# A change to a kernel

A Trainium2 kernel in raw Bass. Each change is traced through the code before it is run; then its result is given, and at the end why.

## The inputs

From the reference program:

~~~python
kernel_name = 'mk_recurrent_d1_jaxref_r8_604d7a'
~~~

The reference program's inputs, by name, type and shape:

~~~text
L0_attn_x: float32 [4, 1024, 128]
L0_attn_ln1_w: float32 [6, 128]
L0_attn_ln1_b: float32 [6, 128]
L0_attn_wq: float32 [6, 128, 128]
L0_attn_wk: float32 [6, 128, 128]
L0_attn_wv: float32 [6, 128, 128]
L0_attn_wo: float32 [6, 128, 128]
L0_attn_bo: float32 [6, 128]
L0_attn_ln2_w: float32 [6, 128]
L0_attn_ln2_b: float32 [6, 128]
L0_attn_w1: float32 [6, 128, 512]
L0_attn_w2: float32 [6, 512, 128]
L0_ffn_router_w: float32 [8, 128]
L0_ffn_router_b: float32 [8]
L0_ffn_expert_w: float32 [8, 128, 128]
L0_ffn_expert_b: float32 [8, 128]
~~~

## The kernel

This version passes the check below. Parts that the changes do not touch are left out, as marked.

~~~python
from contextlib import ExitStack
import concourse.bass as bass
from concourse import mybir
ALU = mybir.AluOpType
ACT = mybir.ActivationFunctionType
AX_X = mybir.AxisListType.X
F32 = mybir.dt.float32
F32R = mybir.dt.float32r
I32 = mybir.dt.int32
EPS = 1e-5
SLOPE = 0.01
def build_program(nc, x_in, ln_params, wq, wk, wv, wo, bo, w1, w2, router_wT, router_b, expert_wT, expert_b, out):
    NBATCH, T, D = x_in.shape
    L = wq.shape[0]
    FF = w1.shape[2]
    E = router_wT.shape[1]
    H = 8
    DH = D // H
    P = 128
    NT = T // P
    HALF = T // 2
    NC = FF // P
    NF = 2 * NC
    assert NBATCH == 4 and D == P and NT == 8 and NC == 4 and E == 8
    with ExitStack() as ctx:
        def sb(name, shape, dt=F32):
            return ctx.enter_context(nc.sbuf_tensor(name, shape, dt))
        def ps(name, shape):
            return ctx.enter_context(nc.psum_tensor(name, shape, F32))
        def sem(name):
            return ctx.enter_context(nc.semaphore(name))
        psT = ps("psT", [P, T])
        psM = ps("psM", [P, T])
        psY = ps("psY", [P, HALF])
        psS = ps("psS", [P, HALF])
        psH = ps("psH", [P, 2, HALF])
        xraw = sb("xraw", [P, NBATCH, T])
        X = sb("X", [P, NBATCH, T])
        gate = sb("gate", [P, NBATCH, T])
# ... lines 40 to 52 left out
        ident = sb("ident", [P, P])
        head_mask = sb("head_mask", [P, P])
        ones = sb("ones", [P, P])
        eighth = sb("eighth", [1, P])
        minus_half = sb("minus_half", [P, NT])
# ... lines 58 to 61 left out
        negmean = sb("negmean", [P, 2, NT])
        veps = sb("veps", [P, 2, NT])
        rstd = sb("rstd", [P, 2, NT])
        shift = sb("shift", [P, 2, NT])
        xh1 = sb("xh1", [P, 2, T])
        xnT = sb("xnT", [P, T])
# ... lines 68 to 85 left out
        xn2_hi = sb("xn2_hi", [P, T], F32R)
        xn2_lo = sb("xn2_lo", [P, T], F32R)
        hsl = sb("hsl", [P, 2, HALF])
        hid = sb("hid", [P, NC, HALF])
        ewn = sb("ewn", [P, E, D])
        ew_hi = sb("ew_hi", [P, E, D], F32R)
        ew_lo = sb("ew_lo", [P, E, D], F32R)
        rwT = sb("rwT", [P, E])
        rb_bc = sb("rb_bc", [P, E])
        eb_diag = sb("eb_diag", [NT * E, NT, D])
        lg = sb("lg", [P, NT, E])
        lmax = sb("lmax", [P, NT])
        eq = sb("eq", [P, NT, E])
        lmax2 = sb("lmax2", [P, NT])
        pick = sb("pick", [P, NT, E])
        le = sb("le", [P, NT, E])
        lsum = sb("lsum", [P, NT])
        lrec = sb("lrec", [P, NT])
        pickT = sb("pickT", [NT * E, P])
        ebuf = sb("ebuf", [P, 2, E, D])
        S = {}
        def sig(name):
            if name not in S:
                S[name] = sem(name)
            return S[name]
        def wait(eng, name, value):
            if isinstance(value, int) and value <= 0:
                return
            eng.wait_ge(sig(name), value)
        def tile(a, t):
            return a[:, t * P:(t + 1) * P]
        def by_head(a):
            return a.rearrange("p (g d) -> p g d", d=DH)
        def over_head(a):
            return a.unsqueeze(2).broadcast_to([P, NT * H, DH])
        def xb(a, b, lo=0, n=T):
            if isinstance(b, int):
                return a[:, b, lo:lo + n]
            return a[:, :, :].rearrange("p b t -> p (b t)")[:, bass.ds(b * T + lo, n)]
        def of_layer(a, l, lo, n):
            flat = a[:, :, :, :].rearrange("p l c d -> p (l c d)") if len(a.shape) == 4 \
                else a[:, :, :].rearrange("p l d -> p (l d)")
            w = flat.shape[1] // L
            if isinstance(l, int):
                return flat[:, l * w + lo:l * w + lo + n]
            return flat[:, bass.ds(l * w + lo, n)]
        def param(k, l):
            if isinstance(l, int):
                return lnp[:, k, l:l + 1]
            return lnp[:, k, bass.ds(l, 1)]
        def batches(eng, body):
            body(0)
            with eng.Fori(1, NBATCH) as b:
                body(b)
        def slots(eng, slot):
            for j in range(4):
                slot(0, j)
            with eng.Fori(1, L) as l:
                for j in range(4):
                    slot(l, j)
            for j in range(2):
                slot(L, j)
        def items(l, j):
            def there(lag):
                if isinstance(l, int):
                    n = 4 * l + j - lag
                    return 0 <= n < 4 * L
                return True
            return (there(0), l), (there(1), l if j >= 1 else l - 1), (there(2), l if j >= 2 else l - 1)
        def norm1_next(l, j):
            n = 4 * l + j
            return not isinstance(n, int) or n + 1 < 4 * L
        block = ctx.enter_context(nc.Block())
        @block.sync
        def _(sp):
            for b in range(NBATCH):
                sp.dma_start(xraw[:, b, :], x_in[b].rearrange("(p t) d -> p (t d)", p=P)) \
                    .then_inc(sig("x_loaded"), 16)
                if b == 0:
                    sp.dma_start(rb_bc[:, :], router_b.rearrange("(a e) -> a e", a=1).broadcast_to([P, E])) \
                        .then_inc(sig("router_loaded"), 16)
                    sp.dma_start(ewn[:, :, :], expert_wT) \
                        .then_inc(sig("expert_loaded"), 16)
            for l in range(L):
                sp.dma_start(wk_all[:, l, :], wk[l]).then_inc(sig("attn_loaded"), 16)
                sp.dma_start(wq_all[:, l, :], wq[l]).then_inc(sig("attn_loaded"), 16)
                sp.dma_start(wv_all[:, l, :], wv[l]).then_inc(sig("attn_loaded"), 16)
                sp.dma_start(wo_all[:, l, :], wo[l]).then_inc(sig("attn_loaded"), 16)
                sp.dma_start(w1_all[:, l, :], w1[l]).then_inc(sig("ffn_loaded"), 16)
                sp.dma_start(w2_all[:, l, :, :], w2[l].rearrange("(p c) d -> p c d", c=NC)) \
                    .then_inc(sig("ffn_loaded"), 16)
            for b in range(NBATCH):
                sp.wait_ge(sig("out_ready"), b + 1)
                sp.dma_start(out[b].rearrange("(p t) d -> p (t d)", p=P), xraw[:, b, :]) \
                    .then_inc(sig("stored"), 16)
            sp.wait_ge(sig("stored"), 16 * NBATCH)
        @block.tensor
        def _(pe):
            def transposes(dst, src):
                for t in range(NT):
                    last = nc.tensor.transpose(tile(dst, t), tile(src, t), ident[:, :])
                return last
            def split_product(dst, hi_w, lo_w, hi_x, lo_x):
                nc.tensor.matmul(dst, hi_w, hi_x, start=True, stop=False)
                nc.tensor.matmul(dst, lo_w, hi_x, start=False, stop=False)
                return nc.tensor.matmul(dst, hi_w, lo_x, start=False, stop=True)
            pe.wait_ge(sig("const_ready"), 5)
            def expert_batch(b):
                wait(pe, "xh0_ready", b + 1)
                wait(pe, "xn0T_ready", b)
                transposes(psT, xh1[:, 0, :]).then_inc(sig("t0_done"), 1)
                wait(pe, "xn0T_ready", b + 1)
                pe.wait_ge(sig("router_loaded"), 32)
                wait(pe, "z_ready", b)
                for t in range(NT):
                    last = nc.tensor.matmul(psS[:, t * E:(t + 1) * E], tile(xnT, t), rwT[:, :],
                                            start=True, stop=True)
                last.then_inc(sig("logits_done"), 1)
                wait(pe, "xn0_split", b + 1)
                pe.wait_ge(sig("ew_split"), 1)
                for t in range(NT):
                    for h in range(2):
                        wait(pe, "picked", 2 * NT * b + 2 * t + h - 1 if t else 2 * NT * b)
                        last = split_product(psM[:, h * HALF:(h + 1) * HALF], tile(xn2_hi, t), tile(xn2_lo, t),
                                             ew_hi[:, 4 * h:4 * h + 4, :], ew_lo[:, 4 * h:4 * h + 4, :])
                        last.then_inc(sig("experts_done"), 1)
                pe.wait_ge(sig("const_ready"), 5)
                wait(pe, "pick_ready", b + 1)
                nc.tensor.transpose(psY[0:NT * E, 0:P], pick[:, :, :].rearrange("p t e -> p (t e)"), ident[:, :]) \
                    .then_inc(sig("pickT_done"), 1)
                wait(pe, "pickT_ready", b + 1)
                pe.wait_ge(sig("eb_loaded"), 16 * NT)
                for h in range(2):
                    for t in range(4):
                        last = nc.tensor.matmul(psH[:, h, t * P:(t + 1) * P], pickT[:, :],
                                                eb_diag[:, 4 * h + t, :], start=True, stop=True)
                last.then_inc(sig("ebias_done"), 1)
            batches(pe, expert_batch)
            def w1_step(f, i):
                half, c = i // NC, i % NC
                if c == 0:
                    wait(pe, "xn2_lo_ready", 2 * f + half + 1)
                wait(pe, "hid_ready", NF * f + i - 1)
                cols = slice(half * HALF, (half + 1) * HALF)
                split_product(psH[:, i % 2, :], w1_hi[:, c, :], w1_lo[:, c, :], xn2_hi[:, cols], xn2_lo[:, cols]) \
                    .then_inc(sig("h_done"), 1)
# ... lines 232 to 241 left out
            def slot(l, j):
# ... lines 243 to 317 left out
                if norm1_next(l, j):
                    wait(pe, "xh1_ready", NT * (n + 2))
                    wait(pe, "qsmT_ready", n + 1)
                    wait(pe, "xn2_ready", n)
                    transposes(psT, xh1[:, (j + 1) % 2, :]).then_inc(sig("t1_done"), 1)
                ffn_step(9)
            wait(pe, "ffn_loaded", 16 * 2 * L)
            wait(pe, "attn_loaded", 16 * 4 * L)
            wait(pe, "param_loaded", 16 * 2)
            wait(pe, "ones_ready", 1)
            wait(pe, "z_ready", NBATCH)
            wait(pe, "xh1_ready", NT)
            transposes(psT, xh1[:, 0, :]).then_inc(sig("t1_done"), 1)
            slots(pe, slot)
        @block.scalar
        def _(act):
            act.dma_start(rwT[:, :], router_wT).then_inc(sig("router_loaded"), 16)
            act.dma_start(lnp[:, :, :], ln_params).then_inc(sig("param_loaded"), 16)
            act.dma_start(bo_row[:, :, :], bo.rearrange("l (a d) -> a l d", a=1)).then_inc(sig("param_loaded"), 16)
            act.wait_ge(sig("expert_loaded"), 16)
            nc.scalar.activation(ew_hi[:, :, :], ewn[:, :, :], ACT.Copy) \
                .then_inc(sig("ew_hi_ready"), 1)
            def router_batch(b):
                wait(act, "t0_done", b + 1)
                nc.scalar.activation(xnT[:, :], psT[:, :], ACT.Copy).then_inc(sig("xn0T_ready"), 1)
                nc.scalar.activation(xb(X, b), xh1[:, 0, :], ACT.Copy).then_inc(sig("x0_ready"), 1)
                wait(act, "lsub_ready", b + 1)
                nc.scalar.activation(le[:, :, :], lg[:, :, :], ACT.Exp).then_inc(sig("lexp_ready"), 1)
            batches(act, router_batch)
            def gate_batch(b):
                wait(act, "z_ready", b + 1)
                nc.scalar.activation(xb(gate, b), xb(gate, b), ACT.Silu).then_inc(sig("gate_ready"), 1)
            batches(act, gate_batch)
            def slot(l, j):
                (attn, _), (norm2, lm), (ffn, _) = items(l, j)
                n = 4 * l + j
                f = n - 2
                def slope(i):
                    if ffn:
                        wait(act, "h_done", NF * f + i + 1)
                        nc.scalar.activation(hsl[:, i % 2, :], psH[:, i % 2, :], ACT.Copy, scale=SLOPE) \
                            .then_inc(sig("hsl_ready"), 1)
                def normalise(norm, tiles):
                    if not (norm2, norm1_next(l, j))[norm == 0]:
                        return
                    if tiles.start == 0 and norm == 0:
                        wait(act, "ln1_shift", n + 2)
                        wait(act, "g_done", n)
                    elif tiles.start == 0:
                        wait(act, "ln2_shift", n)
                        wait(act, "t2_done", n - 1)
                    dst = xh1[:, (j + 1) % 2, :] if norm == 0 else xh2
                    batch = (j + 1) % 4 if norm == 0 else (j - 1) % 4
                    for t in tiles:
                        nc.scalar.activation(tile(dst, t), xb(X, batch, t * P, P), ACT.Identity,
                                             bias=shift[:, norm, t:t + 1], scale=rstd[:, norm, t:t + 1]) \
                            .then_inc(sig(("xh1_ready", "xh2_ready")[norm]), 1)
# ... lines 375 to 406 left out
                if norm2:
                    wait(act, "t2_done", n)
                    wait(act, "xn2_lo_ready", 2 * (n - 1))
                    if j == 1:
                        wait(act, "ln2_staged", l + 1)
                    nc.scalar.activation(xn2[:, :], psT[:, :], ACT.Identity, bias=lns[:, 3:4], scale=lns[:, 2:3]) \
                        .then_inc(sig("xn2_ready"), 1)
                normalise(0, range(4, 8))
            wait(act, "ln1_shift", 1)
            for t in range(NT):
                nc.scalar.activation(tile(xh1[:, 0, :], t), xb(X, 0, t * P, P), ACT.Identity,
                                     bias=shift[:, 0, t:t + 1], scale=rstd[:, 0, t:t + 1]) \
# ... lines 419 to 421 left out
        def _(dve):
            def tile_statistics(norm, name, src, tiles=range(NT)):
                for t in tiles:
                    last = nc.vector.bn_stats(st[:, norm, t, :], src(t))
                last.then_inc(sig(name + "_st"), 1)
            def token_statistics(norm, name, st_count, count):
                wait(dve, name + "_st", st_count)
                nc.vector.tensor_tensor(negmean[:, norm, :], st[:, norm, :, 1], st[:, norm, :, 4], ALU.add)
                nc.vector.tensor_tensor(sdiff[:, norm, :], st[:, norm, :, 1], st[:, norm, :, 4], ALU.subtract)
                nc.vector.tensor_tensor(sdev[:, norm, :], st[:, norm, :, 2], st[:, norm, :, 5], ALU.add) \
                    .then_inc(sig(name + "_sum"), 1)
                wait(dve, name + "_sum", count)
                nc.vector.tensor_tensor(sdiff[:, norm, :], sdiff[:, norm, :], sdiff[:, norm, :], ALU.mult)
                nc.vector.tensor_scalar(negmean[:, norm, :], negmean[:, norm, :], -0.5, None, ALU.mult)
                nc.vector.tensor_scalar(sdev[:, norm, :], sdev[:, norm, :], 1.0 / D, EPS, ALU.mult, ALU.add) \
                    .then_inc(sig(name + "_sq"), 1)
                wait(dve, name + "_sq", count)
                nc.vector.scalar_tensor_tensor(veps[:, norm, :], sdiff[:, norm, :], 0.25, sdev[:, norm, :],
                                               ALU.mult, ALU.add).then_inc(sig(name + "_var"), 1)
            dve.wait_ge(sig("ew_hi_ready"), 1)
            nc.vector.tensor_tensor(ew_lo[:, :, :], ewn[:, :, :], ew_hi[:, :, :].bitcast(F32), ALU.subtract) \
                .then_inc(sig("ew_split"), 1)
            nc.vector.memset(ones[:, :], 1.0)
            nc.vector.memset(eighth[:, :], 1.0 / H).then_inc(sig("ones_ready"), 1)
            dve.wait_ge(sig("ones_ready"), 1)
            dve.wait_ge(sig("mask_ready"), 1)
            dve.wait_ge(sig("rank_ready"), E)
            dve.wait_ge(sig("x_loaded"), 16 * NBATCH)
            dve.wait_ge(sig("router_loaded"), 32)
            def expert_batch(b):
                tile_statistics(0, "n0", lambda t: xb(xraw, b, t * P, P))
                token_statistics(0, "n0", b + 1, b + 1)
                wait(dve, "n0_rstd", b + 1)
                wait(dve, "t0_done", b)
                wait(dve, "x0_ready", b)
                for t in range(NT):
                    last = nc.vector.tensor_scalar(tile(xh1[:, 0, :], t), xb(xraw, b, t * P, P),
                                                   negmean[:, 0, t:t + 1], rstd[:, 0, t:t + 1],
                                                   ALU.add, ALU.mult)
                last.then_inc(sig("xh0_ready"), 1)
                wait(dve, "xn0T_ready", b + 1)
                nc.vector.tensor_copy(xn2_hi[:, :], xnT[:, :]).then_inc(sig("xn0_hi_ready"), 1)
                wait(dve, "logits_done", b + 1)
                nc.vector.tensor_tensor(lg[:, :, :], psS[:, 0:NT * E].rearrange("p (t e) -> p t e", e=E),
                                        rb_bc[:, :].unsqueeze(1).broadcast_to([P, NT, E]), ALU.add) \
                    .then_inc(sig("lg_ready"), 1)
                wait(dve, "lg_ready", b + 1)
                nc.vector.tensor_reduce(lmax[:, :], lg[:, :, :], AX_X, ALU.max).then_inc(sig("lmax_ready"), 1)
                wait(dve, "lmax_ready", b + 1)
                nc.vector.tensor_tensor(eq[:, :, :], lg[:, :, :],
# ... lines 472 to 479 left out
                    .then_inc(sig("score_ready"), 1)
                wait(dve, "score_ready", b + 1)
                nc.vector.tensor_reduce(lmax2[:, :], eq[:, :, :], AX_X, ALU.max).then_inc(sig("lmax2_ready"), 1)
                wait(dve, "lexp_ready", b + 1)
                nc.vector.tensor_reduce(lsum[:, :], le[:, :, :], AX_X, ALU.add).then_inc(sig("lsum_ready"), 1)
                wait(dve, "lsum_ready", b + 1)
                nc.vector.reciprocal(lrec[:, :], lsum[:, :]).then_inc(sig("lrec_ready"), 1)
                wait(dve, "lmax2_ready", b + 1)
                nc.vector.tensor_tensor(pick[:, :, :], eq[:, :, :],
                                        lmax2[:, :].unsqueeze(2).broadcast_to([P, NT, E]), ALU.is_equal) \
                    .then_inc(sig("first_ready"), 1)
                wait(dve, "first_ready", b + 1)
                wait(dve, "lrec_ready", b + 1)
                nc.vector.tensor_tensor(pick[:, :, :], pick[:, :, :],
                                        lrec[:, :].unsqueeze(2).broadcast_to([P, NT, E]), ALU.mult) \
                    .then_inc(sig("pick_ready"), 1)
                wait(dve, "pick_ready", b + 1)
                for t in range(NT):
                    for h in range(2):
                        wait(dve, "experts_done", 2 * NT * b + 2 * t + h + 1)
                        wait(dve, "summed", NT * b + t - 1 if t >= 2 else NT * b)
                        nc.vector.tensor_tensor(
                            ebuf[:, t % 2, 4 * h:4 * h + 4, :],
                            psM[:, h * HALF:(h + 1) * HALF].rearrange("p (e d) -> p e d", d=D),
                            pick[:, t, 4 * h:4 * h + 4].unsqueeze(2).broadcast_to([P, 4, D]), ALU.mult) \
                            .then_inc(sig("picked"), 1)
                wait(dve, "pickT_done", b + 1)
                nc.vector.tensor_copy(pickT[:, :], psY[0:NT * E, 0:P]).then_inc(sig("pickT_ready"), 1)
                wait(dve, "ebias_done", b + 1)
                wait(dve, "summed", NT * (b + 1))
                nc.vector.tensor_tensor(xb(gate, b), xb(gate, b), psH[:, :, :].rearrange("p a b -> p (a b)"),
                                        ALU.add).then_inc(sig("z_ready"), 1)
            batches(dve, expert_batch)
            def add_y(f, batch, half):
                wait(dve, "y_done", 2 * f + half + 1)
                nc.vector.tensor_tensor(xb(X, batch, half * HALF, HALF), xb(X, batch, half * HALF, HALF), psY[:, :],
                                        ALU.add).then_inc(sig("y_added"), 1)
            def norm1_half(batch, half):
                tile_statistics(0, "ln1", lambda t: xb(X, batch, t * P, P), range(4 * half, 4 * half + 4))
            def slot(l, j):
# ... lines 520 to 525 left out
                def leaky(i):
                    if ffn:
                        wait(dve, "hsl_ready", NF * f + i + 1)
                        nc.vector.tensor_tensor(hid[:, i % NC, :], psH[:, i % 2, :], hsl[:, i % 2, :], ALU.max) \
                            .then_inc(sig("hid_ready"), 1)
# ... lines 531 to 584 left out
                    norm1_half((j + 1) % 4, 1)
                leaky(3)
                if norm1_next(l, j):
                    wait(dve, "ln1_shift", n + 1)
                    token_statistics(0, "ln1", 2 * n + 4, n + 2)
                if attn:
                    wait(dve, "expq_ready", n + 1)
                    nc.vector.tensor_reduce(qsum[:, :], by_head(qe[:, :]), AX_X, ALU.add) \
# ... lines 593 to 626 left out
            wait(dve, "ffn_loaded", 16 * 2 * L)
            wait(dve, "x0_ready", NBATCH)
            norm1_half(0, 0)
            norm1_half(0, 1)
            token_statistics(0, "ln1", 2, 1)
            norm1_half(1, 0)
            slots(dve, slot)
            add_y(4 * L - 1, 3, 1)
            wait(dve, "gate_ready", NBATCH)
            for b in range(NBATCH):
                if b == NBATCH - 1:
                    wait(dve, "y_added", 2 * 4 * L)
# ... lines 639 to 641 left out
        def _(pool):
# ... lines 643 to 656 left out
            nc.gpsimd.affine_select(out=by, in_=by, compare_op=ALU.is_ge, fill=0.0, base=DH - 1,
                                    pattern=[[DH, H], [0, DH]], channel_multiplier=-1) \
                .then_inc(sig("mask_ready"), 1)
            for e in range(E):
                nc.gpsimd.memset(rank[:, e:e + 1], float(E - e)).then_inc(sig("rank_ready"), 1)
            def expert_batch(b):
                wait(pool, "n0_var", b + 1)
                nc.gpsimd.tensor_tensor(rstd[:, 0, :], veps[:, 0, :], minus_half[:, :], ALU.pow) \
                    .then_inc(sig("n0_rstd"), 1)
                wait(pool, "xn0_hi_ready", b + 1)
                nc.gpsimd.tensor_tensor(xn2_lo[:, :], xnT[:, :], xn2_hi[:, :].bitcast(F32), ALU.subtract) \
                    .then_inc(sig("xn0_split"), 1)
                for t in range(NT):
                    wait(pool, "picked", 2 * NT * b + 2 * t + 2)
                    a = ebuf[:, t % 2, :, :]
                    nc.gpsimd.tensor_tensor(a[:, 0:4, :], a[:, 0:4, :], a[:, 4:8, :], ALU.add) \
                        .then_inc(sig("sum4"), 1)
                    wait(pool, "sum4", NT * b + t + 1)
                    nc.gpsimd.tensor_tensor(a[:, 0:2, :], a[:, 0:2, :], a[:, 2:4, :], ALU.add) \
                        .then_inc(sig("sum2"), 1)
                    wait(pool, "sum2", NT * b + t + 1)
                    nc.gpsimd.tensor_tensor(xb(gate, b, t * P, P), a[:, 0, :], a[:, 1, :], ALU.add) \
                        .then_inc(sig("summed"), 1)
            batches(pool, expert_batch)
            def reciprocal_deviations(norm, name, count):
                wait(pool, name + "_var", count)
                nc.gpsimd.tensor_tensor(rstd[:, norm, :], veps[:, norm, :], minus_half[:, :], ALU.pow) \
                    .then_inc(sig(name + "_rstd"), 1)
                wait(pool, name + "_rstd", count)
                nc.gpsimd.tensor_tensor(shift[:, norm, :], negmean[:, norm, :], rstd[:, norm, :], ALU.mult) \
                    .then_inc(sig(name + "_shift"), 1)
            def slot(l, j):
                (attn, _), (norm2, _), (ffn, _) = items(l, j)
                n = 4 * l + j
                f = n - 2
                if ffn:
                    wait(pool, "xn2_hi_ready", f + 1)
                    for h in range(2):
                        cols = slice(h * HALF, (h + 1) * HALF)
                        nc.gpsimd.tensor_tensor(xn2_lo[:, cols], xn2[:, cols], xn2_hi[:, cols].bitcast(F32),
                                                ALU.subtract).then_inc(sig("xn2_lo_ready"), 1)
                if norm2:
                    wait(pool, "xh2_ready", NT * (n - 1))
                    reciprocal_deviations(1, "ln2", n)
                if norm1_next(l, j):
                    wait(pool, "xh1_ready", NT * (n + 1))
                    reciprocal_deviations(0, "ln1", n + 2)
                if attn:
                    wait(pool, "qrec_ready", n + 1)
                    wait(pool, "tq_done", n)
                    nc.gpsimd.tensor_tensor(by_head(qsm[:, :]), by_head(qe[:, :]), over_head(qrec[:, :]), ALU.mult) \
                        .then_inc(sig("qsm_ready"), 1)
                if attn and j == 1:
                    wait(pool, "w1_hi_ready", l + 1)
                    nc.gpsimd.tensor_tensor(w1_lo[:, :, :],
                                            of_layer(w1_all, l, 0, FF).rearrange("p (m c) -> p c m", c=NC),
                                            w1_hi[:, :, :].bitcast(F32), ALU.subtract).then_inc(sig("w1_staged"), 1)
            reciprocal_deviations(0, "ln1", 1)
            slots(pool, slot)
            for b in range(NBATCH):
                wait(pool, "gated", b + 1)
                nc.gpsimd.tensor_tensor(xraw[:, b, :], xraw[:, b, :], gate[:, b, :], ALU.add) \
                    .then_inc(sig("out_ready"), 1)
_OUTS = [((4, 1024, 128), 'float32')]
def kernel(**inputs):
# ... lines 722 to 736 left out
    for name, value in laid_out.items():
        value = _np.ascontiguousarray(value)
        arrays[f"in_{name}_dram"] = value
        args.append(nc.dram_tensor(f"in_{name}_dram", value.shape, _mybir.dt.from_np(value.dtype),
                                   kind="ExternalInput").ap())
    for i, (shape, dtype) in enumerate(_OUTS):
        dt = _mybir.dt.from_np(_np.dtype(dtype))
        args.append(nc.dram_tensor(f"out_{i}_dram", shape, dt, kind="ExternalOutput").ap())
# ... lines 745 to 748 left out
~~~

## The check

Each version is built for the chip and then run in the instruction-level simulator with its race detector on. The run must end, and the outputs must be finite and agree with the reference within bounds. A version can fail by a data race, a semaphore race, a deadlock, NaN or inf, wrong values, a read of memory that it has not written, or a refusal by the build. The simulator fills memory that was never written with NaN and refuses most reads of bytes that still belong to an earlier tile. The race detector takes semaphore waits and drains, with what follows from them, as order. Queue order serves between TensorE's matmuls and transposes, except in the row-tile case below; on another engine it does not order a compute instruction's write after an earlier compute instruction's read, whatever the distance. It also counts as data races, when nothing orders them, two engines on one PSUM bank and 32-partition quadrant, reads included; two matmuls from different row tiles of one tiling mode into one bank and quadrant; and two Pool instructions in which different Q7 cores both read or both write the same 16 partitions, the cores being counted from each operand's start partition. A wait on an engine's compute instruction covers its earlier compute instructions. Most reads of SBUF or PSUM bytes last written under another tensor's name are refused, padding included.

## Change 1, to the kernel above

~~~diff
--- before.py
+++ after.py
@@ -102,7 +102,20 @@
         lsum = sb("lsum", [P, NT])
         lrec = sb("lrec", [P, NT])
         pickT = sb("pickT", [NT * E, P])
-        ebuf = sb("ebuf", [P, 2, E, D])
+        NBUF = 4
+        ebuf = sb("ebuf", [P, NBUF, E, D])
+        ACT_PRODUCT = (0, 2, 4, 6)
+        DVE_SUM = (3, 7)
+        def act_products(t):
+            return sum(u < t for u in ACT_PRODUCT)
+        def dve_products(t):
+            return 2 * t - act_products(t)
+        def dve_sums(t):
+            return sum(u < t for u in DVE_SUM)
+        def pool_sums(t):
+            return t - dve_sums(t)
+        def through(upto, b, t):
+            return upto(NT) * b + upto(t + 1) if t >= 0 else upto(NT) * (b - 1) + upto(NT + t + 1)
         S = {}
         def sig(name):
             if name not in S:
@@ -134,9 +147,10 @@
                 return lnp[:, k, l:l + 1]
             return lnp[:, k, bass.ds(l, 1)]
         def batches(eng, body):
-            body(0)
-            with eng.Fori(1, NBATCH) as b:
-                body(b)
+            body(0, True)
+            with eng.Fori(1, NBATCH - 1) as b:
+                body(b, True)
+            body(NBATCH - 1, False)
         def slots(eng, slot):
             for j in range(4):
                 slot(0, j)
@@ -158,14 +172,11 @@
         block = ctx.enter_context(nc.Block())
         @block.sync
         def _(sp):
-            for b in range(NBATCH):
+            sp.dma_start(xraw[:, 0, :], x_in[0].rearrange("(p t) d -> p (t d)", p=P)).then_inc(sig("x_first_loaded"), 16)
+            sp.dma_start(ewn[:, :, :], expert_wT).then_inc(sig("expert_loaded"), 16)
+            for b in range(1, NBATCH):
                 sp.dma_start(xraw[:, b, :], x_in[b].rearrange("(p t) d -> p (t d)", p=P)) \
                     .then_inc(sig("x_loaded"), 16)
-                if b == 0:
-                    sp.dma_start(rb_bc[:, :], router_b.rearrange("(a e) -> a e", a=1).broadcast_to([P, E])) \
-                        .then_inc(sig("router_loaded"), 16)
-                    sp.dma_start(ewn[:, :, :], expert_wT) \
-                        .then_inc(sig("expert_loaded"), 16)
             for l in range(L):
                 sp.dma_start(wk_all[:, l, :], wk[l]).then_inc(sig("attn_loaded"), 16)
                 sp.dma_start(wq_all[:, l, :], wq[l]).then_inc(sig("attn_loaded"), 16)
@@ -189,38 +200,53 @@
                 nc.tensor.matmul(dst, hi_w, hi_x, start=True, stop=False)
                 nc.tensor.matmul(dst, lo_w, hi_x, start=False, stop=False)
                 return nc.tensor.matmul(dst, hi_w, lo_x, start=False, stop=True)
-            pe.wait_ge(sig("const_ready"), 5)
-            def expert_batch(b):
+            def normalised_tiles(b):
+                pe.wait_ge(sig("const_ready"), 5)
                 wait(pe, "xh0_ready", b + 1)
-                wait(pe, "xn0T_ready", b)
                 transposes(psT, xh1[:, 0, :]).then_inc(sig("t0_done"), 1)
+            def logits(b):
+                pe.wait_ge(sig("router_loaded"), 32)
                 wait(pe, "xn0T_ready", b + 1)
-                pe.wait_ge(sig("router_loaded"), 32)
-                wait(pe, "z_ready", b)
                 for t in range(NT):
                     last = nc.tensor.matmul(psS[:, t * E:(t + 1) * E], tile(xnT, t), rwT[:, :],
                                             start=True, stop=True)
                 last.then_inc(sig("logits_done"), 1)
-                wait(pe, "xn0_split", b + 1)
-                pe.wait_ge(sig("ew_split"), 1)
+            def picked_bias(b, half):
+                wait(pe, "pickT_ready", b + 1)
+                wait(pe, "bias_added", 2 * b + half)
+                for t in range(4):
+                    last = nc.tensor.matmul(tile(psY, t), pickT[:, :], eb_diag[:, 4 * half + t, :],
+                                            start=True, stop=True)
+                last.then_inc(sig("ebias_done"), 1)
+            def expert_batch(b, more):
                 for t in range(NT):
+                    if t % 4 == 0:
+                        wait(pe, "xn0_lo_ready", 2 * b + t // 4 + 1)
+                    bank = (psM[:, :], psH[:, :, :].rearrange("p a b -> p (a b)"))[t % 2]
+                    wait(pe, "picked_dve", through(dve_products, b, t - 2))
+                    wait(pe, "picked_act", through(act_products, b, t - 2))
                     for h in range(2):
-                        wait(pe, "picked", 2 * NT * b + 2 * t + h - 1 if t else 2 * NT * b)
-                        last = split_product(psM[:, h * HALF:(h + 1) * HALF], tile(xn2_hi, t), tile(xn2_lo, t),
-                                             ew_hi[:, 4 * h:4 * h + 4, :], ew_lo[:, 4 * h:4 * h + 4, :])
-                        last.then_inc(sig("experts_done"), 1)
-                pe.wait_ge(sig("const_ready"), 5)
-                wait(pe, "pick_ready", b + 1)
-                nc.tensor.transpose(psY[0:NT * E, 0:P], pick[:, :, :].rearrange("p t e -> p (t e)"), ident[:, :]) \
-                    .then_inc(sig("pickT_done"), 1)
-                wait(pe, "pickT_ready", b + 1)
-                pe.wait_ge(sig("eb_loaded"), 16 * NT)
-                for h in range(2):
-                    for t in range(4):
-                        last = nc.tensor.matmul(psH[:, h, t * P:(t + 1) * P], pickT[:, :],
-                                                eb_diag[:, 4 * h + t, :], start=True, stop=True)
-                last.then_inc(sig("ebias_done"), 1)
+                        split_product(bank[:, h * HALF:(h + 1) * HALF], tile(xn2_hi, t), tile(xn2_lo, t),
+                                      ew_hi[:, 4 * h:4 * h + 4, :], ew_lo[:, 4 * h:4 * h + 4, :]) \
+                            .then_inc(sig("experts_done"), 1)
+                    if t in (0, 1) and not (isinstance(b, int) and b == 0):
+                        picked_bias(b - 1, t)
+                    if t == 3:
+                        pe.wait_ge(sig("const_ready"), 5)
+                        wait(pe, "bias_added", 2 * b)
+                        nc.tensor.transpose(psY[0:NT * E, 0:P], pick[:, :, :].rearrange("p t e -> p (t e)"),
+                                            ident[:, :]).then_inc(sig("pickT_done"), 1)
+                        if more:
+                            normalised_tiles(b + 1)
+                    if t == 5 and more:
+                        logits(b + 1)
+            normalised_tiles(0)
+            logits(0)
+            pe.wait_ge(sig("ew_split"), 1)
+            pe.wait_ge(sig("eb_loaded"), 16 * NT)
             batches(pe, expert_batch)
+            for half in range(2):
+                picked_bias(NBATCH - 1, half)
             def w1_step(f, i):
                 half, c = i // NC, i % NC
                 if c == 0:
@@ -325,29 +351,69 @@
             wait(pe, "attn_loaded", 16 * 4 * L)
             wait(pe, "param_loaded", 16 * 2)
             wait(pe, "ones_ready", 1)
-            wait(pe, "z_ready", NBATCH)
+            wait(pe, "picked_dve", NBATCH * dve_products(NT))
+            wait(pe, "picked_act", NBATCH * act_products(NT))
+            wait(pe, "bias_added", 2 * NBATCH)
             wait(pe, "xh1_ready", NT)
             transposes(psT, xh1[:, 0, :]).then_inc(sig("t1_done"), 1)
             slots(pe, slot)
         @block.scalar
         def _(act):
             act.dma_start(rwT[:, :], router_wT).then_inc(sig("router_loaded"), 16)
+            act.dma_start(rb_bc[:, :], router_b.rearrange("(a e) -> a e", a=1).broadcast_to([P, E])) \
+                .then_inc(sig("router_loaded"), 16)
             act.dma_start(lnp[:, :, :], ln_params).then_inc(sig("param_loaded"), 16)
             act.dma_start(bo_row[:, :, :], bo.rearrange("l (a d) -> a l d", a=1)).then_inc(sig("param_loaded"), 16)
+            def normalise_input(b):
+                wait(act, "ln1_shift", b + 1)
+                wait(act, "t0_done", b)
+                wait(act, "x0_ready", b)
+                for t in range(NT):
+                    last = nc.scalar.activation(tile(xh1[:, 0, :], t), xb(xraw, b, t * P, P), ACT.Identity,
+                                                bias=shift[:, 0, t:t + 1], scale=rstd[:, 0, t:t + 1])
+                last.then_inc(sig("xh0_ready"), 1)
+            def residual_stream(b):
+                wait(act, "xh0_ready", b + 1)
+                nc.scalar.activation(xb(X, b), xh1[:, 0, :], ACT.Copy).then_inc(sig("x0_ready"), 1)
+            def feature_major(b):
+                wait(act, "t0_done", b + 1)
+                wait(act, "xn0_lo_ready", 2 * b)
+                nc.scalar.activation(xnT[:, :], psT[:, :], ACT.Copy).then_inc(sig("xn0T_ready"), 1)
+            def router_exponentials(b):
+                wait(act, "lsub_ready", b + 1)
+                nc.scalar.activation(le[:, :, :], lg[:, :, :], ACT.Exp).then_inc(sig("lexp_ready"), 1)
+            def expert_batch(b, more):
+                for t in range(NT):
+                    if t in ACT_PRODUCT:
+                        wait(act, "experts_done", 2 * NT * b + 2 * t + 2)
+                        wait(act, "pick_ready", b + 1)
+                        wait(act, "dve_summed", through(dve_sums, b, t - NBUF))
+                        wait(act, "pool_summed", through(pool_sums, b, t - NBUF))
+                        bank = (psM[:, HALF:], psH[:, 1, :])[t % 2]
+                        for e in range(4):
+                            last = nc.scalar.activation(ebuf[:, t % NBUF, 4 + e, :], tile(bank, e), ACT.Copy,
+                                                        scale=pick[:, t, 4 + e:5 + e])
+                        last.then_inc(sig("picked_act"), 1)
+                    if more and t == 2:
+                        normalise_input(b + 1)
+                    if more and t == 4:
+                        feature_major(b + 1)
+                        residual_stream(b + 1)
+                if more:
+                    router_exponentials(b + 1)
+            normalise_input(0)
             act.wait_ge(sig("expert_loaded"), 16)
             nc.scalar.activation(ew_hi[:, :, :], ewn[:, :, :], ACT.Copy) \
                 .then_inc(sig("ew_hi_ready"), 1)
-            def router_batch(b):
-                wait(act, "t0_done", b + 1)
-                nc.scalar.activation(xnT[:, :], psT[:, :], ACT.Copy).then_inc(sig("xn0T_ready"), 1)
-                nc.scalar.activation(xb(X, b), xh1[:, 0, :], ACT.Copy).then_inc(sig("x0_ready"), 1)
-                wait(act, "lsub_ready", b + 1)
-                nc.scalar.activation(le[:, :, :], lg[:, :, :], ACT.Exp).then_inc(sig("lexp_ready"), 1)
-            batches(act, router_batch)
-            def gate_batch(b):
-                wait(act, "z_ready", b + 1)
-                nc.scalar.activation(xb(gate, b), xb(gate, b), ACT.Silu).then_inc(sig("gate_ready"), 1)
-            batches(act, gate_batch)
+            feature_major(0)
+            residual_stream(0)
+            router_exponentials(0)
+            batches(act, expert_batch)
+            def gates():
+                wait(act, "bias_added", 2 * NBATCH)
+                for b in range(NBATCH):
+                    last = nc.scalar.activation(gate[:, b, :], gate[:, b, :], ACT.Silu)
+                last.then_inc(sig("gate_ready"), 1)
             def slot(l, j):
                 (attn, _), (norm2, lm), (ffn, _) = items(l, j)
                 n = 4 * l + j
@@ -361,7 +427,7 @@
                     if not (norm2, norm1_next(l, j))[norm == 0]:
                         return
                     if tiles.start == 0 and norm == 0:
-                        wait(act, "ln1_shift", n + 2)
+                        wait(act, "ln1_shift", NBATCH + n + 2)
                         wait(act, "g_done", n)
                     elif tiles.start == 0:
                         wait(act, "ln2_shift", n)
@@ -412,7 +478,9 @@
                     nc.scalar.activation(xn2[:, :], psT[:, :], ACT.Identity, bias=lns[:, 3:4], scale=lns[:, 2:3]) \
                         .then_inc(sig("xn2_ready"), 1)
                 normalise(0, range(4, 8))
-            wait(act, "ln1_shift", 1)
+                if isinstance(n, int) and n == 0:
+                    gates()
+            wait(act, "ln1_shift", NBATCH + 1)
             for t in range(NT):
                 nc.scalar.activation(tile(xh1[:, 0, :], t), xb(X, 0, t * P, P), ACT.Identity,
                                      bias=shift[:, 0, t:t + 1], scale=rstd[:, 0, t:t + 1]) \
@@ -438,29 +506,20 @@
                 wait(dve, name + "_sq", count)
                 nc.vector.scalar_tensor_tensor(veps[:, norm, :], sdiff[:, norm, :], 0.25, sdev[:, norm, :],
                                                ALU.mult, ALU.add).then_inc(sig(name + "_var"), 1)
-            dve.wait_ge(sig("ew_hi_ready"), 1)
-            nc.vector.tensor_tensor(ew_lo[:, :, :], ewn[:, :, :], ew_hi[:, :, :].bitcast(F32), ALU.subtract) \
-                .then_inc(sig("ew_split"), 1)
-            nc.vector.memset(ones[:, :], 1.0)
-            nc.vector.memset(eighth[:, :], 1.0 / H).then_inc(sig("ones_ready"), 1)
-            dve.wait_ge(sig("ones_ready"), 1)
-            dve.wait_ge(sig("mask_ready"), 1)
-            dve.wait_ge(sig("rank_ready"), E)
-            dve.wait_ge(sig("x_loaded"), 16 * NBATCH)
-            dve.wait_ge(sig("router_loaded"), 32)
-            def expert_batch(b):
-                tile_statistics(0, "n0", lambda t: xb(xraw, b, t * P, P))
-                token_statistics(0, "n0", b + 1, b + 1)
-                wait(dve, "n0_rstd", b + 1)
-                wait(dve, "t0_done", b)
-                wait(dve, "x0_ready", b)
-                for t in range(NT):
-                    last = nc.vector.tensor_scalar(tile(xh1[:, 0, :], t), xb(xraw, b, t * P, P),
-                                                   negmean[:, 0, t:t + 1], rstd[:, 0, t:t + 1],
-                                                   ALU.add, ALU.mult)
-                last.then_inc(sig("xh0_ready"), 1)
+            def input_statistics(b, half):
+                tile_statistics(0, "ln1", lambda t: xb(xraw, b, t * P, P), range(4 * half, 4 * half + 4))
+            def input_variances(b):
+                wait(dve, "ln1_shift", b)
+                token_statistics(0, "ln1", 2 * b + 2, b + 1)
+            def split_input(b, half):
+                cols = slice(half * HALF, (half + 1) * HALF)
+                wait(dve, "experts_done", 2 * NT * (b - 1) + NT * (half + 1))
                 wait(dve, "xn0T_ready", b + 1)
-                nc.vector.tensor_copy(xn2_hi[:, :], xnT[:, :]).then_inc(sig("xn0_hi_ready"), 1)
+                nc.vector.tensor_copy(xn2_hi[:, cols], xnT[:, cols]).then_inc(sig("xn0_hi_ready"), 1)
+                wait(dve, "xn0_hi_ready", 2 * b + half + 1)
+                nc.vector.tensor_tensor(xn2_lo[:, cols], xnT[:, cols], xn2_hi[:, cols].bitcast(F32),
+                                        ALU.subtract).then_inc(sig("xn0_lo_ready"), 1)
+            def route(b):
                 wait(dve, "logits_done", b + 1)
                 nc.vector.tensor_tensor(lg[:, :, :], psS[:, 0:NT * E].rearrange("p (t e) -> p t e", e=E),
                                         rb_bc[:, :].unsqueeze(1).broadcast_to([P, NT, E]), ALU.add) \
@@ -480,35 +539,80 @@
                     .then_inc(sig("score_ready"), 1)
                 wait(dve, "score_ready", b + 1)
                 nc.vector.tensor_reduce(lmax2[:, :], eq[:, :, :], AX_X, ALU.max).then_inc(sig("lmax2_ready"), 1)
+                wait(dve, "lmax2_ready", b + 1)
+                nc.vector.tensor_tensor(eq[:, :, :], eq[:, :, :],
+                                        lmax2[:, :].unsqueeze(2).broadcast_to([P, NT, E]), ALU.is_equal) \
+                    .then_inc(sig("first_ready"), 1)
                 wait(dve, "lexp_ready", b + 1)
                 nc.vector.tensor_reduce(lsum[:, :], le[:, :, :], AX_X, ALU.add).then_inc(sig("lsum_ready"), 1)
                 wait(dve, "lsum_ready", b + 1)
                 nc.vector.reciprocal(lrec[:, :], lsum[:, :]).then_inc(sig("lrec_ready"), 1)
-                wait(dve, "lmax2_ready", b + 1)
-                nc.vector.tensor_tensor(pick[:, :, :], eq[:, :, :],
-                                        lmax2[:, :].unsqueeze(2).broadcast_to([P, NT, E]), ALU.is_equal) \
-                    .then_inc(sig("first_ready"), 1)
                 wait(dve, "first_ready", b + 1)
                 wait(dve, "lrec_ready", b + 1)
-                nc.vector.tensor_tensor(pick[:, :, :], pick[:, :, :],
+                wait(dve, "pickT_done", b)
+                wait(dve, "picked_act", act_products(NT) * b)
+                nc.vector.tensor_tensor(pick[:, :, :], eq[:, :, :],
                                         lrec[:, :].unsqueeze(2).broadcast_to([P, NT, E]), ALU.mult) \
                     .then_inc(sig("pick_ready"), 1)
                 wait(dve, "pick_ready", b + 1)
+            def add_bias(b, half):
+                wait(dve, "ebias_done", 2 * b + half + 1)
+                wait(dve, "pool_summed", through(pool_sums, b, 4 * half + 3))
+                wait(dve, "dve_summed", through(dve_sums, b, 4 * half + 3))
+                nc.vector.tensor_tensor(xb(gate, b, half * HALF, HALF), xb(gate, b, half * HALF, HALF), psY[:, :],
+                                        ALU.add).then_inc(sig("bias_added"), 1)
+            def expert_batch(b, more):
                 for t in range(NT):
                     for h in range(2):
+                        if h == 1 and t in ACT_PRODUCT:
+                            continue
                         wait(dve, "experts_done", 2 * NT * b + 2 * t + h + 1)
-                        wait(dve, "summed", NT * b + t - 1 if t >= 2 else NT * b)
+                        wait(dve, "dve_summed", through(dve_sums, b, t - NBUF))
+                        wait(dve, "pool_summed", through(pool_sums, b, t - NBUF))
+                        bank = (psM[:, h * HALF:(h + 1) * HALF], psH[:, h, :])[t % 2]
                         nc.vector.tensor_tensor(
-                            ebuf[:, t % 2, 4 * h:4 * h + 4, :],
-                            psM[:, h * HALF:(h + 1) * HALF].rearrange("p (e d) -> p e d", d=D),
+                            ebuf[:, t % NBUF, 4 * h:4 * h + 4, :],
+                            bank.rearrange("p (e d) -> p e d", d=D),
                             pick[:, t, 4 * h:4 * h + 4].unsqueeze(2).broadcast_to([P, 4, D]), ALU.mult) \
-                            .then_inc(sig("picked"), 1)
-                wait(dve, "pickT_done", b + 1)
-                nc.vector.tensor_copy(pickT[:, :], psY[0:NT * E, 0:P]).then_inc(sig("pickT_ready"), 1)
-                wait(dve, "ebias_done", b + 1)
-                wait(dve, "summed", NT * (b + 1))
-                nc.vector.tensor_tensor(xb(gate, b), xb(gate, b), psH[:, :, :].rearrange("p a b -> p (a b)"),
-                                        ALU.add).then_inc(sig("z_ready"), 1)
+                            .then_inc(sig("picked_dve"), 1)
+                    if t in DVE_SUM:
+                        wait(dve, "picked_dve", through(dve_products, b, t))
+                        wait(dve, "picked_act", through(act_products, b, t))
+                        nc.vector.tensor_reduce(xb(gate, b, t * P, P),
+                                                ebuf[:, t % NBUF, :, :].rearrange("p e d -> p d e"), AX_X, ALU.add) \
+                            .then_inc(sig("dve_summed"), 1)
+                    if t in (1, 2) and not (isinstance(b, int) and b == 0):
+                        add_bias(b - 1, t - 1)
+                    if t == 0:
+                        split_input(b, 1)
+                    if t == 0 and more:
+                        input_statistics(b + 1, 0)
+                    if t == 1 and more:
+                        input_statistics(b + 1, 1)
+                        input_variances(b + 1)
+                    if t == 3:
+                        wait(dve, "pickT_done", b + 1)
+                        nc.vector.tensor_copy(pickT[:, :], psY[0:NT * E, 0:P]).then_inc(sig("pickT_ready"), 1)
+                    if t == 5 and more:
+                        split_input(b + 1, 0)
+                if more:
+                    route(b + 1)
+            dve.wait_ge(sig("x_first_loaded"), 16)
+            input_statistics(0, 0)
+            input_statistics(0, 1)
+            input_variances(0)
+            nc.vector.memset(ones[:, :], 1.0)
+            nc.vector.memset(eighth[:, :], 1.0 / H).then_inc(sig("ones_ready"), 1)
+            dve.wait_ge(sig("ew_hi_ready"), 1)
+            nc.vector.tensor_tensor(ew_lo[:, :, :], ewn[:, :, :], ew_hi[:, :, :].bitcast(F32), ALU.subtract) \
+                .then_inc(sig("ew_split"), 1)
+            split_input(0, 0)
+            dve.wait_ge(sig("ones_ready"), 1)
+            dve.wait_ge(sig("mask_ready"), 1)
+            dve.wait_ge(sig("rank_ready"), E)
+            dve.wait_ge(sig("router_loaded"), 32)
+            route(0)
+            dve.wait_ge(sig("x_loaded"), 16 * (NBATCH - 1))
             batches(dve, expert_batch)
             def add_y(f, batch, half):
                 wait(dve, "y_done", 2 * f + half + 1)
@@ -585,8 +689,8 @@
                     norm1_half((j + 1) % 4, 1)
                 leaky(3)
                 if norm1_next(l, j):
-                    wait(dve, "ln1_shift", n + 1)
-                    token_statistics(0, "ln1", 2 * n + 4, n + 2)
+                    wait(dve, "ln1_shift", NBATCH + n + 1)
+                    token_statistics(0, "ln1", 2 * NBATCH + 2 * n + 4, NBATCH + n + 2)
                 if attn:
                     wait(dve, "expq_ready", n + 1)
                     nc.vector.tensor_reduce(qsum[:, :], by_head(qe[:, :]), AX_X, ALU.add) \
@@ -628,11 +732,14 @@
             wait(dve, "x0_ready", NBATCH)
             norm1_half(0, 0)
             norm1_half(0, 1)
-            token_statistics(0, "ln1", 2, 1)
+            wait(dve, "ln1_shift", NBATCH)
+            token_statistics(0, "ln1", 2 * NBATCH + 2, NBATCH + 1)
             norm1_half(1, 0)
+            for half in range(2):
+                add_bias(NBATCH - 1, half)
             slots(dve, slot)
             add_y(4 * L - 1, 3, 1)
-            wait(dve, "gate_ready", NBATCH)
+            wait(dve, "gate_ready", 1)
             for b in range(NBATCH):
                 if b == NBATCH - 1:
                     wait(dve, "y_added", 2 * 4 * L)
@@ -659,25 +766,6 @@
                 .then_inc(sig("mask_ready"), 1)
             for e in range(E):
                 nc.gpsimd.memset(rank[:, e:e + 1], float(E - e)).then_inc(sig("rank_ready"), 1)
-            def expert_batch(b):
-                wait(pool, "n0_var", b + 1)
-                nc.gpsimd.tensor_tensor(rstd[:, 0, :], veps[:, 0, :], minus_half[:, :], ALU.pow) \
-                    .then_inc(sig("n0_rstd"), 1)
-                wait(pool, "xn0_hi_ready", b + 1)
-                nc.gpsimd.tensor_tensor(xn2_lo[:, :], xnT[:, :], xn2_hi[:, :].bitcast(F32), ALU.subtract) \
-                    .then_inc(sig("xn0_split"), 1)
-                for t in range(NT):
-                    wait(pool, "picked", 2 * NT * b + 2 * t + 2)
-                    a = ebuf[:, t % 2, :, :]
-                    nc.gpsimd.tensor_tensor(a[:, 0:4, :], a[:, 0:4, :], a[:, 4:8, :], ALU.add) \
-                        .then_inc(sig("sum4"), 1)
-                    wait(pool, "sum4", NT * b + t + 1)
-                    nc.gpsimd.tensor_tensor(a[:, 0:2, :], a[:, 0:2, :], a[:, 2:4, :], ALU.add) \
-                        .then_inc(sig("sum2"), 1)
-                    wait(pool, "sum2", NT * b + t + 1)
-                    nc.gpsimd.tensor_tensor(xb(gate, b, t * P, P), a[:, 0, :], a[:, 1, :], ALU.add) \
-                        .then_inc(sig("summed"), 1)
-            batches(pool, expert_batch)
             def reciprocal_deviations(norm, name, count):
                 wait(pool, name + "_var", count)
                 nc.gpsimd.tensor_tensor(rstd[:, norm, :], veps[:, norm, :], minus_half[:, :], ALU.pow) \
@@ -685,6 +773,24 @@
                 wait(pool, name + "_rstd", count)
                 nc.gpsimd.tensor_tensor(shift[:, norm, :], negmean[:, norm, :], rstd[:, norm, :], ALU.mult) \
                     .then_inc(sig(name + "_shift"), 1)
+            def expert_batch(b, more):
+                for t in range(NT):
+                    if more and t == 2:
+                        wait(pool, "xh0_ready", b + 1)
+                        reciprocal_deviations(0, "ln1", b + 2)
+                    if t in DVE_SUM:
+                        continue
+                    wait(pool, "picked_dve", through(dve_products, b, t))
+                    wait(pool, "picked_act", through(act_products, b, t))
+                    a = ebuf[:, t % NBUF, :, :]
+                    nc.gpsimd.tensor_tensor(a[:, 0:4, :], a[:, 0:4, :], a[:, 4:8, :], ALU.add) \
+                        .then_inc(sig("sum4"), 1)
+                    wait(pool, "sum4", through(pool_sums, b, t))
+                    nc.gpsimd.tensor_tensor(a[:, 0:2, :], a[:, 0:2, :], a[:, 2:4, :], ALU.add) \
+                        .then_inc(sig("sum2"), 1)
+                    wait(pool, "sum2", through(pool_sums, b, t))
+                    nc.gpsimd.tensor_tensor(xb(gate, b, t * P, P), a[:, 0, :], a[:, 1, :], ALU.add) \
+                        .then_inc(sig("pool_summed"), 1)
             def slot(l, j):
                 (attn, _), (norm2, _), (ffn, _) = items(l, j)
                 n = 4 * l + j
@@ -700,7 +806,7 @@
                     reciprocal_deviations(1, "ln2", n)
                 if norm1_next(l, j):
                     wait(pool, "xh1_ready", NT * (n + 1))
-                    reciprocal_deviations(0, "ln1", n + 2)
+                    reciprocal_deviations(0, "ln1", NBATCH + n + 2)
                 if attn:
                     wait(pool, "qrec_ready", n + 1)
                     wait(pool, "tq_done", n)
@@ -712,6 +818,9 @@
                                             of_layer(w1_all, l, 0, FF).rearrange("p (m c) -> p c m", c=NC),
                                             w1_hi[:, :, :].bitcast(F32), ALU.subtract).then_inc(sig("w1_staged"), 1)
             reciprocal_deviations(0, "ln1", 1)
+            batches(pool, expert_batch)
+            wait(pool, "xh0_ready", NBATCH)
+            reciprocal_deviations(0, "ln1", NBATCH + 1)
             slots(pool, slot)
             for b in range(NBATCH):
                 wait(pool, "gated", b + 1)
~~~

### Trace

1. The hunks, in the diff's order.
- `ebuf` grows from 2 to 4 slots (8 to 16 KiB per partition), and counting helpers are added.
- `batches` peels the last batch and passes `more`.
- SP: `x_first_loaded` is new, `x_loaded` covers three DMAs, and `rb_bc` moves to ACT's queue.
- PE: experts alternate between `psM` and `psH`, the bias goes to `psY`, and batch b+1 is prepared inside batch b. The layer prologue gets new waits.
- ACT: it takes input normalisation, `xnT`, X, exponentials and half-tile products. `gates()` moves behind slot 0, and `ln1_shift` counts gain NBATCH.
- DVE: statistics use `ln1`, `xn2_lo` is split here, routing goes through `eq`, and DVE sums tiles 3 and 7 and adds the bias by halves.
- Pool: six sums per batch, with rstd and shift for inputs.

2. Counts. `act_products(8)`=4, `dve_products(8)`=12, `dve_sums(8)`=2, `pool_sums(8)`=6. For t=-2, `through(dve_products, b, -2)` is 12(b-1)+10, which is tile 6 of the previous batch. At b=0 it is -2 and skipped, at b=1 it is 10, at b=3 it is 34. The count after tile 6 is 14-4=10, so it matches.

3. Can PE overwrite a bank still being read? Tile t waits for both product counts through t-2. `psM` and `psH` are two banks each. Every tile in `ACT_PRODUCT` is even, so ACT reads only the second `psM` bank. DVE reads the first `psM` bank and both `psH` banks. The `picked_dve` and `picked_act` waits close it, and ACT and DVE never share a bank here.

4. `ebuf` slots. Tile 0 of batch 1 reuses slot 0, last used by tile 4: `through(pool_sums,1,-4)`=5-1=4, and Pool's fourth sum is tile 4. Tile 3 of batch 1 waits `dve_summed` 2 and `pool_summed` 6, which covers tile 7. Tile 7 waits `dve_summed` 2b+1 and `pool_summed` 6b+3. Both writers, ACT and DVE, carry these waits.

5. `psY` has three uses. `picked_bias(b-1,0)` waits `pickT_ready` b, so the copy out of `psY` is over. Half 1 waits `bias_added` 2(b-1)+1. The transpose at t=3 waits `bias_added` 2b. Is `pick` written before that transpose, now that PE's `pick_ready` wait is gone? At t=3 PE has waited for `picked_dve` of tile 1, whose DVE instruction follows `wait(dve, "pick_ready", b + 1)`. Ordered.

6. Rewriting `pick` in `route(b+1)`: PE's read is covered by `pickT_done` b+1 and ACT's by `picked_act` 4(b+1). DVE's own reads precede `lg_ready`, waited for inside route. `eq` is updated in place elementwise after `lmax2_ready`, and the multiply waits for `first_ready`. Left-out lines 472-479 stand inside route and are not judged.

7. The `xn2` halves. `split_input(b+1,0)` at t=5 waits `experts_done` 16b+8, so tiles 0-3 have been read. `split_input(b,1)` at t=0 waits 16b. The low part waits `xn0_hi_ready` 2b+half+1. PE waits 2b+1 at tile 0 and 2b+2 at tile 4. `feature_major(b+1)` overwrites `xnT` after `xn0_lo_ready` 2b+2 and `t0_done` b+2; the latter follows `logits(b)` on PE. `psT` is free through the `xn0T_ready` wait in `logits(b)`.

8. `xh1`, X and statistics. `normalise_input(b+1)` waits `ln1_shift` b+2, `t0_done` b+1 and `x0_ready` b+1. Pool rewrites rstd and shift after `xh0_ready` b+1. DVE rewrites negmean and veps after `ln1_shift` b+1. `ln1_st` is 8 after the inputs, 10 for the prologue (`2*NBATCH+2`), and 12 in slot 0. These match the new constants.

9. Startup. `xraw` 0 is loaded before its statistics, and batches 1-3 wait 48; ACT's reads follow through `ln1_shift`. `rb_bc` and `rwT` are together 32. `ew_split` covers `ew_hi`. Is Pool's first `pow` ordered after the fill of `minus_half`? Formerly `n0_var` followed DVE's `rank_ready` wait. Now `ln1_var` 1 comes before that wait, so that chain is gone. The fill is in left-out lines 643-656, where Pool's own in-place mask building may supply a wait. The Trainium skill (GPSIMD Engine Reference) says consecutive Pool instructions are not a barrier between cores, but a core's own partitions are its own here. This stays a small open risk.

10. Deadlock trial, batch b. DVE finishes the variances of b+1 at t=1, Pool gives the shift before its tile 2, and ACT normalises after product 2. PE issues all of tile 3's experts and then waits for `xh0_ready`. DVE at t=3 needs `picked_act` through tile 3, given before ACT normalises. DVE at t=5 needs `xn0T_ready` b+2, which ACT gives after product 4; its `t0_done` comes at PE's t=3. `logits(b+1)` at PE's t=5 feeds route at the end, and the exponentials wait only for `lsub_ready`. No cycle.

11. Tail. PE's `picked_bias(3,1)` waits `bias_added` 7. DVE's `add_bias(3,0)` stands behind `ffn_loaded`, X and `ln1_shift` 4, none of which needs that PE instruction. PE then waits 48, 16 and 8 before the layer stage, which frees `psM`, `psH` and `psY`; `psS` was read before `pick_ready`. ACT's first layer write of `xh1` follows `t0_done` 4. `gates()` waits `bias_added` 8 and increments once, against a wait for 1.

12. Operands. ACT's Copy takes a `[P,1]` scale from SBUF; the Trainium skill (ScalarE: Activation LUTs) allows a per-partition pointer scale. Pool touches only SBUF. DVE's reduce reads a permuted view of eight fp32 elements and writes `gate`, ordered by both picked counts. The space total cannot be formed because declarations are left out. The add over `gate` waits for `pool_summed` and `dve_summed` through tile 4*half+3: 3 and 1, then 6 and 2.

13. No printed line leads to a failure. The riskiest access is the rewrite of a PSUM bank by tile t's experts while ACT and DVE drain tile t-2, closed by the two `through(..., t - 2)` waits. The residual risks are the `minus_half` fill and the unseen SBUF total. The forecast is a pass.

Verdict before the run: it passes the check (chance of passing: 80 in 100).

### Result

The version passed the check.

## Why change 1 passed

A near version deadlocked:

~~~text
DeadlockException: Deadlock detected!
simulate(): machine quiescent with 6 timeline(s) still parked — deadlock:
  The program has branches, so an instruction said to be still to come may never run.
  Core 0: PE is stuck at I-115 (EventSemaphore, just before kernel.py:211): router_loaded (Sem110) is 16 and must be >= 32. Everything found on this core that adds to it has run; ACT I-1902 (DMACopy, kernel.py:362) is the last in program order.
  Core 0: DVE is stuck at I-2699 (EventSemaphore, just before kernel.py:522): router_loaded (Sem110) is 16 and must be >= 32. Everything found on this core that adds to it has run; ACT I-1902 (DMACopy, kernel.py:362) is the last in program order.
[cut]
~~~

From that version to this one:

~~~diff
--- before.py
+++ after.py
@@ -361,4 +361,6 @@
         def _(act):
             act.dma_start(rwT[:, :], router_wT).then_inc(sig("router_loaded"), 16)
+            act.dma_start(rb_bc[:, :], router_b.rearrange("(a e) -> a e", a=1).broadcast_to([P, E])) \
+                .then_inc(sig("router_loaded"), 16)
             act.dma_start(lnp[:, :, :], ln_params).then_inc(sig("param_loaded"), 16)
             act.dma_start(bo_row[:, :, :], bo.rearrange("l (a d) -> a l d", a=1)).then_inc(sig("param_loaded"), 16)
~~~

The change removes `rb_bc` from SP's queue together with its `.then_inc(sig("router_loaded"), 16)`, yet both consumers still wait for 32. PE does so in `logits` and DVE before `route(0)`. The sum holds because ACT now starts two DMAs on that semaphore: `rwT` adds 16 and the re-homed `rb_bc` adds 16.

The near version lacks only the ACT `rb_bc` DMA. Its message says `router_loaded` "is 16 and must be >= 32", that everything adding to it has run, and that an ACT DMACopy is the last such instruction in program order; the hunk that starts at line 361 puts the `rwT` load on line 362, the line that the message names. PE and DVE park there.

Lowering the wait to 16 would have removed this deadlock but left `rb_bc` unloaded (not run). No other printed line fills `rb_bc`, which the `lg` add in `route` reads.

The rule is in the code: full increments of 16 per DMA must add up to the waited total. The Trainium skill (DMA: Bandwidth & Descriptors) likewise says only the full 16 of a DMA means its data landed.

The rest holds, among other waits, through the `through(...)` waits on the `psM` and `psH` banks and `ebuf` slots, and through `ln1_shift` counts raised by NBATCH.

On a chip. No chip run of this version is shown, and a pass in the simulator leaves that open.

The trace in hindsight. The forecast was right. Step 9 meets the line that decides the near pair: "`rb_bc` and `rwT` are together 32", which recounts as 16 + 16. Step 13 named another access as the riskiest, the PSUM rewrite at tile t, closed by the two `t - 2` waits; those counts also recount correctly. The pass settles, for the checker, the doubts over the `minus_half` fill (step 9) and the SBUF total (step 12). Both rested on left-out lines, as did the part of routing set aside in step 6. How the fill is ordered before the first `pow` stays unprinted.

To carry over. When a DMA moves from one engine's queue to another, add up every increment left on its semaphore against each wait's total, and check that the buffer is still loaded somewhere before its first read.
